# A change to a kernel

A Trainium2 kernel in raw Bass for eight cores. Each change is traced through the code before it is run; then its result is given, and at the end why.

## The inputs

From the reference program:

~~~python
kernel_name = 'mk_macaron_d1_jaxref_1024_dc22c5'
~~~

The reference program's inputs, by name, type and shape, before any split over the cores:

~~~text
L0_attn_x: float32 [2, 8192, 1024]
L0_attn_w_disp: float32 [1024, 256]
L0_attn_b_disp: float32 [256]
L0_attn_w_val: float32 [1024, 1024]
L0_attn_b_val: float32 [1024]
L0_attn_rel_pos_emb: float32 [32, 16]
L0_attn_w_state: float32 [16, 16]
L0_attn_b_state: float32 [16]
L0_attn_w_strain: float32 [16, 16]
L0_attn_b_strain: float32 [16]
L0_attn_w_state_i: float32 [16, 16]
L0_attn_w_state_j: float32 [16, 16]
L0_attn_w_pos: float32 [16, 16]
L0_attn_w_bond_out: float32 [16, 1]
L0_attn_b_bond_out: float32 [1]
L0_attn_w_damage: float32 [16, 16]
L0_attn_b_damage: float32 [16]
L0_attn_w_damage_out: float32 [16, 1]
L0_attn_b_damage_out: float32 [1]
L0_attn_w_cproj: float32 [1024, 1024]
L0_attn_b_cproj: float32 [1024]
L0_ffn_W1: float32 [1024, 4096]
L0_ffn_b1: float32 [4096]
L0_ffn_quantum_phases: float32 [4096]
L0_ffn_quantum_weights_real: float32 [4096]
L0_ffn_quantum_weights_imag: float32 [4096]
L0_ffn_W2: float32 [4096, 1024]
L0_ffn_b2: float32 [1024]
~~~

## The kernel

This version passes the check below. Parts that the changes do not touch are left out, as marked.

~~~python
import math
import numpy as np
import concourse.bass as bass
import concourse.mybir as mybir
from concourse.bass import AP
from concourse.bass_utils import run_bass_kernel_spmd
F32 = mybir.dt.float32
F32R = mybir.dt.float32r
AF = mybir.ActivationFunctionType
AL = mybir.AluOpType
AX = mybir.AxisListType
B, T, C = 2, 8192, 1024
NH, BD, HS, DELTA = 16, 16, 64, 32
# ... lines 14 to 16 left out
NCHUNK, CH = 4, 512
NJT, JT = 4, 128
HB, HALO = 64, 62
XS = HB + CH
QS = XS // 2
TCOL = HALO + CH
KC = C // 128
NU = 32
SLOT = 7 * 512
SROW = NH * 128
# ... lines 27 to 40 left out
class Marks:
# ... lines 42 to 47 left out
    def up(self, name, point=0, by=1):
        self.now[name] = self.now.get(name, 0) + by
        self.table[name, point] = self.now[name]
        return self.sem(name), by
    def dma(self, name, point=0):
        return self.up(name, point, 16)
    def at(self, name, point=0):
        return self.sem(name), self.table[name, point] if self.known else 1
# ... lines 56 to 64 left out
def program(nc, M):
    up, dma, at = M.up, M.dma, M.at
# ... lines 67 to 79 left out
    scratch = nc.dram_tensor("scratch", [NJT * 128 * SROW], F32, kind="Internal")
# ... lines 81 to 85 left out
    wr = SA("wr", 3 * SLOT)
# ... lines 87 to 100 left out
    ones_r = nc.alloc_sbuf_tensor("ones_r", [128, 128], F32R).ap()
    ones_f = SA("ones_f", 128)
    e_rep = SA("e_rep", 32)
    trig, tr_k = SA("trig", 96), SA("tr_k", 96)
    tr_s, tr_c, th = (trig[:, i * 32:(i + 1) * 32] for i in range(3))
    tr_m = tr_k[:, 0:32]
    warm = SA("warm", 2)
    rcol = SA("rcol", 5)
    lnt = SA("lnt", 3 * QS)
    sums = SA("sums", 64)
    ARENA = 32256
    arena = SA("arena", ARENA)
    arena_r = nc.alloc_sbuf_tensor_at(
        "arena_r", [128, ARENA], F32R,
        offset=nc.lookup_mloc(sb["arena"]).addr)
    arena_r, sb["arena_r"] = arena_r.ap(), arena_r
    O_Q, O_LNB, O_H, O_SIN = 0, 4 * 4 * QS, 8064, 10368
    O_MEAN, O_RSTD = 13824, 13824 + XS
    O_S1, O_S5, O_U2, O_U3 = (14976 + i * QS for i in range(4))
    O_ACTS = (16128, 24192)
    O_PRE_B, O_PRE_D, O_ACT_B, O_ACT_D = 0, 2048, 4096, 6144
    O_DISP, O_SQ, O_INVC = 0, 2 * TCOL, 4 * TCOL
    O_WTM, O_WSH = (0, 2048), (4096, 6144)
    O_VAL, O_VALS, O_XN, O_SIG = 8192, 12288, 16384, 25088
    O_ATT, O_QB, O_PB, O_RB = 20992, 25088, 26236, 27384
    O_ST, O_EX, O_BV, O_WBL = 28532, (27136, 27648), 29680, (30704, 31216)
    O_EST = (28532, 31728, 29044, 29680)
    def ar(off, n):
        return arena[:, off:off + n]
    def ar_r(off, n):
        return arena_r[:, off:off + n]
    def grid(name, width, off, *dims):
        return AP(sb[name], off, [[width, 128]] + [list(d) for d in dims])
    def agrid(off, *dims):
        return grid("arena", ARENA, off, *dims)
    def agrid_r(off, *dims):
        return grid("arena_r", ARENA, off, *dims)
    ps = [nc.alloc_psum_tensor("ps%d" % i, [128, 512], F32).ap() for i in range(8)]
    def half_of(key):
        return QS if key[0] in ("a", "ln1", "ln2") and key[1] == 0 else CH // 2
    def x_off(key, kk):
        return kk * XS + (0 if half_of(key) == QS else HB)
    def x_of(key, kk):
        o = x_off(key, kk)
        return x_b[:, o:o + 2 * half_of(key)]
    def x_main(kk):
        return x_b[:, kk * XS + HB:(kk + 1) * XS]
    def xn_of(key, kk):
        o = O_XN + x_off(key, kk)
        return ar(o, 2 * half_of(key))
    def xn_main(kk):
        return ar(O_XN + kk * XS + HB, CH)
    def lnb(kk, which, n):
        return ar_r(O_LNB + kk * 2 * XS + which * XS, n)
    def lnf(kk, which, n):
        return ar(O_LNB + kk * 2 * XS + which * XS, n)
    def slot_of(p, g):
        return (g + (NU if p[0] == "a" else 0)) % 3
    def set_of(p, g):
        if p[0] == "a":
            return 4 * ((g + 1) % 2)
        return 4 * (((g + 1) if g >= 28 and p[1] < NCHUNK - 1 else g) % 2)
    def before(p, g):
        return (p, g - 1) if g > 0 else (("b", p[1] - 1), NU - 1) if p[0] == "a" and p[1] else None
    def hidden(p, g):
        f, b, r = UNITS[g]
        return O_H + (r % 2) * 2 * XS
    def rhs(p, g, typ, kt):
        nh = half_of(p)
        f, b, r = UNITS[g]
        base = O_Q if f == "f1" else O_ACTS[b % 2]
        return ar(base + typ * 4 * QS + kt * nh, nh)
    def f1_index(b, r):
        return UNITS.index(("f1", b, r))
    def sh3(off, at0, n, shift=0):
        return agrid(off + at0 + shift, (TCOL, 2), (1, n))
    def halves(off):
        return agrid(off, (CH, 2), (1, CH))
    def val(j, lo, n):
        return ar(O_VAL + j * C + lo, n)
    def vals(j, lo, n):
        return ar(O_VALS + j * C + lo, n)
    def wblock(off, n):
        return wr[:, off:off + n]
    QPR = ((BD_STATE, O_QB), (BD_STRAIN, O_PB), (BD_DAMAGE, O_RB))
    W_DISP = 3584
    W_VAL = [5632 + 512 * i for i in range(10)] + [512 * i for i in range(6)]
    W_CP = [3584, 4608, 2048, 5632, 6656, 7680, 8704, 9728]
    ORDER = (0, 2, 1, 3)
    VT = [(n, j) for n in range(2) for j in range(NJT)]
    VBANK = (0, 1, 3, 1, 0, 2, 3, 6)
    def val_steps(d):
        d0, first, count = (0, 16, 16) if d < 16 else (16, 32, 8)
        lo = min(count, -(-count * (d - d0) // 15))
        hi = min(count, -(-count * (d - d0 + 1) // 15))
        return [((first + k) // 8, (first + k) % 8) for k in range(lo, hi)]
    VAL_END = [max([d for d in range(DELTA) if (t, KC - 1) in val_steps(d)], default=-1)
               for t in range(8)]
    def in_place(key):
        return key[0] == "ln1" and key[1] > 0
    QC = CH // 2
    def folded(key):
# ... lines 203 to 208 stand in the diff
    def tensor_program(pe):
        def stats(key, base):
            nh = half_of(key)
            for kk in ((0, 6, 7) if folded(key) else range(KC)):
                if kk == 0 and folded(key):
                    pe.wait_ge(*at("sum_x", key))
                else:
                    pe.wait_ge(*at("cast_a" if cast_on_act(key, kk) else "cast_d", (key, kk)))
                for half in range(2):
                    pe.matmul(ps[base + half][:, 0:nh], ones_r,
                              lnb(kk, 0, 2 * nh)[:, half * nh:(half + 1) * nh],
                              start=(kk == 0), stop=(kk == KC - 1))
                if kk == 0 and folded(key):
                    pe.wait_ge(*at("sum_q", key))
                else:
                    pe.wait_ge(*at("square", (key, kk)))
                for half in range(2):
                    mm = pe.matmul(ps[base + 2 + half][:, 0:nh], ones_r,
                                   lnb(kk, 1, 2 * nh)[:, half * nh:(half + 1) * nh],
                                   start=(kk == 0), stop=(kk == KC - 1))
                mm.then_inc(*up("sums", (key, kk)))
        def stats_half(key, half, base):
            nh = half_of(key)
            for kk in (0, 6, 7):
                pe.wait_ge(*(at("sum_x", (key, half)) if kk == 0 else
                             at("cast_d", (key, half, kk))))
                pe.matmul(ps[base + half][:, 0:nh], ones_r,
                          lnb(kk, 0, 2 * nh)[:, half * nh:(half + 1) * nh],
                          start=(kk == 0), stop=(kk == KC - 1))
                pe.wait_ge(*(at("sum_q", (key, half)) if kk == 0 else
                             at("square", (key, half, kk))))
                mm = pe.matmul(ps[base + 2 + half][:, 0:nh], ones_r,
                               lnb(kk, 1, 2 * nh)[:, half * nh:(half + 1) * nh],
                               start=(kk == 0), stop=(kk == KC - 1))
            mm.then_inc(*up("sums", (key, half)))
        def unit(p, g, part="all"):
            f, b, r = UNITS[g]
            nh, w0, s = half_of(p), slot_of(p, g) * SLOT, set_of(p, g)
            first = f == "f1" and b == 0 and r == 0
            def product(a, typ, bank, opens, signal):
                for kt in range(4):
                    mm = pe.matmul(ps[bank][:, 0:nh], wr[:, w0 + a * 512 + kt * 128:
                                                         w0 + a * 512 + (kt + 1) * 128],
                                   rhs(p, g, typ, kt), start=(opens and kt == 0),
                                   stop=(kt == 3), skip_group_check=not opens)
                mm.then_inc(*up(signal, (p, g)))
            def activations(typ):
                if first:
                    ln = ("ln1" if p[0] == "a" else "ln3", p[1])
                    pe.wait_ge(*at("xn", (ln, typ)))
            if part in ("all", "p1"):
                pe.wait_ge(*at("w%d" % slot_of(p, g), (p, g)))
                if f == "f2":
                    pe.wait_ge(*at("act_t", (p, f1_index(b, 3))))
                if p[0] == "a" and p[1] == 0 and g < 2:
                    if g == 1:
                        pe.wait_ge(*at("var", (("ln1", 0), 1)))
                elif p[0] == "a" and g < 2:
                    pe.wait_ge(*at("dve_out", (("b", p[1] - 1), 30 + g)))
                elif p[0] == "b" and g == 0:
                    pe.wait_ge(*at("x_att", (p[1], 1, KC - 2)))
                elif p[0] == "b" and g == 1:
                    pe.wait_ge(*at("var", (("ln3", p[1]), 0)))
# ... lines 272 to 283 left out
            if part in ("all", "rest"):
                if p[0] == "b" and g < 2:
                    pe.wait_ge(*(at("x_att", (p[1], 1, KC - 1)) if g == 0 else
                                 at("var", (("ln3", p[1]), 1))))
# ... lines 288 to 307 left out
        def val_mm(c, t, kk):
# ... lines 309 to 324 left out
            mm = pe.matmul(bank, xn_main(kk)[:, j * 128:(j + 1) * 128],
                           wblock(W_VAL[n * 8 + kk], 512), start=(kk == 0), stop=(kk == KC - 1))
            if kk == KC - 1:
                mm.then_inc(*up("val_mm", (c, t)))
        def estimates(c, j):
            if j >= 2:
                pe.wait_ge(*at("shifted", (c, j - 2)))
            else:
                pe.wait_ge(*at("logit", (c, 3)))
            for i in range(4):
                mm = pe.matmul(ps[j % 2][:, i * 128:(i + 1) * 128],
                               ar(O_EST[i] + j * 128, 128),
                               perm_s[:, (i // 2) * 128:(i // 2 + 1) * 128], start=True, stop=True)
            mm.then_inc(*up("est_mm", (c, j)))
        def turn(c, j, q):
            pe.wait_ge(*at("rd%d%d" % (j % 2, q), (c, j)))
            if (j, q) >= (0, 2):
                jj, qq = (j, q - 2) if q >= 2 else (j - 1, q + 2)
                pe.wait_ge(*at("wbl", (c, jj, qq)))
            for i in range(4):
                tr = pe.transpose(ps[2 + q % 2][:, i * 128:(i + 1) * 128],
                                  ar(O_WSH[j % 2] + (4 * q + i) * 128, 128), iden_s)
            tr.then_inc(*up("sh_t", (c, j, q)))
        def banded(c, j, q):
            bank = ps[4 + (j % 2) * 2 + q // 2]
            pe.wait_ge(*at("wbl", (c, j, q)))
            if q == 0:
                pe.wait_ge(*at("vs%d" % j, c))
            if q % 2 == 0 and j >= 2:
                pe.wait_ge(*at("att", (c, j - 2, q // 2)))
            for i in range(0, 4, 2):
                for b, src in ((0, vals), (1, val)):
                    for odd in range(2):
                        h = 4 * q + i + odd
                        col = ((h // 2) % 4) * 128 + b * 64
                        mm = pe.matmul(bank[odd * 64:(odd + 1) * 64, col:col + 64],
                                       src(j, h * 64, 64),
                                       ar(O_WBL[q % 2] + (i + odd) * 128 + b * 64, 64),
                                       start=True, stop=True)
            mm.then_inc(*up("band_mm", (c, j, q)))
# ... lines 365 to 368 left out
        for c in range(NCHUNK):
# ... lines 370 to 375 left out
            def disp(mi, kk):
                pe.wait_ge(*at("xn2", (c, kk)))
                mm = pe.matmul(ps[mi], wblock(W_DISP + kk * 256 + mi * 128, 128), xn_main(kk),
                               start=(kk == 0), stop=(kk == KC - 1))
                if kk == KC - 1:
                    mm.then_inc(*up("disp_mm", (c, mi)))
            def qpr(i, mi):
                pe.wait_ge(*at("disp_done", (c, mi)))
                pe.matmul(ps[2 + 2 * i + mi], QPR[i][0], ar(O_DISP + mi * TCOL + HALO, CH),
# ... lines 385 to 396 left out
            if c == 0:
                for mi in range(2):
                    for kk in range(KC):
                        mm = pe.matmul(ps[2 + mi][:, 0:HALO],
# ... lines 401 to 403 left out
                    mm.then_inc(*up("disp_mm", ("h", mi)))
                for i, (w, dst) in enumerate(QPR):
# ... lines 406 to 416 left out
            row = O_RSTD + 2 * half_of(key) - CH
            for j in range(NJT):
                mm = pe.matmul(ps[1][:, j:j + 1], arena[0:1, row + j * 128:row + (j + 1) * 128],
                               warm[0:1, 0:1], start=True, stop=True)
            if c == 0:
                mm = pe.matmul(ps[1][0:HB, 4:5], arena[0:1, O_RSTD:O_RSTD + HB], warm[0:1, 0:1],
                               start=True, stop=True)
            mm.then_inc(*up("rcol_mm", c))
# ... lines 425 to 427 left out
            for mi in range(2):
                pe.wait_ge(*at("state", (c, mi)))
                pe.matmul(ps[2 + mi], BD_SI, ar(O_ST + mi * TCOL + HALO, CH), start=True,
                          stop=True).then_inc(*up("si_mm", (c, mi)))
            for mi in range(2):
                pe.matmul(ps[4 + mi], BD_SJ, ar(O_ST + mi * TCOL + HALO, CH), start=True,
# ... lines 434 to 441 left out
            for d in range(DELTA):
# ... lines 443 to 450 left out
                for half in range(2):
                    i = half * 2 + hi
                    gb, gd = grp ^ (2 * half), grp ^ 1 ^ (2 * half)
                    pe.matmul(ps[i][32 * gb:32 * gb + 32, 0:CH], mast_b[:, 3 - dd:35 - dd],
                              act_b[:, half, :], start=(dd == 0), stop=(dd == 3))
                    mm = pe.matmul(ps[4 + i][32 * gd:32 * gd + 32, 0:CH],
                                   mast_d[:, 3 - dd:35 - dd], act_d[:, half, :],
                                   start=(dd == 0), stop=(dd == 3))
                mm.then_inc(*up("logit_mm", (c, d)))
                for t, kk in val_steps(d):
                    val_mm(c, t, kk)
            for kk in range(KC):
                val_mm(c, 5, kk)
            pe.wait_ge(*at("val_out", (c, 4)))
            estimates(c, 0)
            estimates(c, 1)
            for kk in range(KC):
                val_mm(c, 6, kk)
                if kk == 3:
                    estimates(c, 2)
            estimates(c, 3)
            for kk in range(KC):
                val_mm(c, 7, kk)
            if c == 0:
                for n in range(2):
                    for kk in range(KC):
                        mm = pe.matmul(ps[4 + n][0:HB, 0:512], ar(O_XN + kk * XS, HB),
                                       wblock(W_VAL[n * 8 + kk], 512), start=(kk == 0),
                                       stop=(kk == KC - 1))
# ... lines 480 to 493 stand in the diff
                        pe.wait_ge(*at("x_att", (c, half, mo - 2) if mo >= 2 else (c, 0, mo + 6)))
                    for kk in range(KC):
                        mm = pe.matmul(ps[mo % 2][:, 0:QC], wblock(W_CP[mo] + kk * 128, 128),
                                       ar(O_ATT + kk * CH + half * QC, QC), start=(kk == 0),
                                       stop=(kk == KC - 1))
# ... lines 499 to 504 stand in the diff
            unit(("b", c), 0, "p2")
            unit(("b", c), 0, "rest")
            unit(("b", c), 1, "rest")
            p = ("b", c)
            for g in range(2, NU):
                if g == 28 and c < NCHUNK - 1:
                    pe.wait_ge(*at("dve_out", (p, 26)))
                    pe.wait_ge(*at("snap5", (p, 26)))
                    stats(("ln1", c + 1), 0)
                unit(p, g)
    def vector_program(v):
        def done(op):
            op.then_inc(*up("dve_step", "s"))
            v.wait_ge(*M.last("dve_step"))
        def combine_weights(p, g):
            w0 = slot_of(p, g) * SLOT
            def blk(i):
                return wr[:, w0 + i * 512:w0 + (i + 1) * 512]
            v.wait_ge(*at("w%d" % slot_of(p, g), (p, g)))
            done(v.tensor_add(blk(S1), blk(S3), blk(A22)))
            v.tensor_sub(blk(S3), blk(A11), blk(S3))
            done(v.tensor_sub(blk(S2), blk(S1), blk(A11)))
            v.tensor_sub(blk(S4), blk(A12), blk(S2)).then_inc(*up("s_done", (p, g)))
        def average(key, half, base):
            nh = half_of(key)
            v.wait_ge(*at("sums", (key, half if key[0] == "ln3" else KC - 1)))
            done(v.tensor_copy(ar(O_MEAN + half * nh, nh), ps[base + half][:, 0:nh]))
        def variance(key, half, base):
            nh = half_of(key)
            mean, ta = ar(O_MEAN + half * nh, nh), lnt[:, half * QS:half * QS + nh]
            done(v.tensor_mul(ta, mean, mean))
            v.scalar_tensor_tensor(ta, ps[base + 2 + half][:, 0:nh], EPS, ta, AL.add,
                                   AL.subtract).then_inc(*up("var", (key, half)))
        def moments(key, half, base):
            average(key, half, base)
            variance(key, half, base)
        def root(key, half):
            nh = half_of(key)
# ... lines 543 to 548 left out
        def quarter(key, typ, row):
            nh = half_of(key)
            return (agrid(O_Q + typ * 4 * QS, (nh, 4), (1, nh)),
                    agrid(row + (typ % 2) * nh, (0, 4), (1, nh)))
        def centre(key, typ):
            nh = half_of(key)
# ... lines 555 to 562 left out
        def combine_xn(key, typ):
            nh = half_of(key)
# ... lines 565 to 576 left out
        def ln_piece(key, i, base):
            if i == 0:
                moments(key, 0, base)
                if in_place(key):
                    moments(key, 1, base)
# ... lines 582 to 584 left out
                if not in_place(key):
                    moments(key, 1, base)
# ... lines 587 to 600 left out
        def cast(key, kk):
            n = 2 * half_of(key)
            v.tensor_copy(lnb(kk, 0, n), x_of(key, kk)).then_inc(*up("cast_d", (key, kk)))
        def fold_x(key, kk):
            nh = half_of(key)
# ... lines 606 to 610 left out
            total = lnf(0, 0, n)
# ... lines 612 to 617 left out
            if last:
                v.tensor_copy(lnb(0, 0, n), lnf(0, 0, n)).then_inc(*up("sum_x", key))
        def fold_q(key, kk):
            n, last = 2 * half_of(key), kk == 5
            for k in ((0, 1) if kk == 1 else (kk,)):
                v.wait_ge(*at("square", (key, k)))
            done(v.tensor_add(lnf(0, 1, n), lnf(0, 1, n), lnf(kk, 1, n)))
            if last:
                v.tensor_copy(lnb(0, 1, n), lnf(0, 1, n)).then_inc(*up("sum_q", key))
# ... lines 627 to 636 left out
        def hidden_tail(p, g):
            f, b, r = UNITS[g]
            n, h = 2 * half_of(p), hidden(p, g)
# ... lines 640 to 645 left out
        def combine_acts(p, g):
            f, b, r = UNITS[g]
            nh = half_of(p)
# ... lines 649 to 655 left out
        def unit(p, g):
            f, b, r = UNITS[g]
            nh, s = half_of(p), set_of(p, g)
# ... lines 659 to 712 left out
        v.tensor_copy(ones_r, ones_f).then_inc(*up("dve_setup"))
        key = ("ln1", 0)
        for kk in range(KC):
# ... lines 716 to 724 left out
        for c in range(NCHUNK):
# ... lines 726 to 728 left out
            nh = half_of(key)
# ... lines 730 to 749 left out
            row = O_RSTD + 2 * nh - CH
            def displaced(point, mi, n, bank, factor, at0):
                dst = ar(O_DISP + mi * TCOL + at0, n)
                v.wait_ge(*at("disp_mm", (point, mi)))
                done(v.tensor_mul(dst, bank, ar(factor, n)))
                v.tensor_scalar_add(dst, dst, bdisps[:, mi:mi + 1]).then_inc(
                    *up("disp_done", (point, mi)))
            for mi in range(2):
                displaced(c, mi, CH, ps[mi], row, HALO)
# ... lines 759 to 765 left out
            else:
                for i, (w, dst) in enumerate(QPR):
                    op = v.tensor_copy(sh3(dst, 0, HALO), carry[:, i * 2 * HALO:(i + 1) * 2 * HALO]
# ... lines 769 to 771 left out
            for mi in range(2):
                m0 = mi * TCOL
                v.wait_ge(*at("qpr", (c, 0, mi)))
                for i, sft in enumerate((1, 2, 4, 8, 16)):
# ... lines 776 to 791 left out
            for mi in range(2):
                v.wait_ge(*at("si_mm", (c, mi)))
                v.tensor_sub(ar(O_BV + mi * CH, CH), ps[2 + mi],
                             ar(O_PB + mi * TCOL + HALO, CH)).then_inc(*up("bv", (c, mi)))
            for mi in range(2):
                v.wait_ge(*at("sj_mm", (c, mi)))
                pcol = ar(O_PB + mi * TCOL + HALO, CH)
# ... lines 799 to 816 left out
            for i, (w, dst) in enumerate(QPR):
                op = v.tensor_copy(carry[:, i * 2 * HALO:(i + 1) * 2 * HALO]
                                   .rearrange("p (m t) -> p m t", m=2), sh3(dst, CH, HALO))
            op.then_inc(*up("carried", c))
            v.wait_ge(*at("gelu_d", (c, DELTA - 1)))
            for wi in range(2):
                v.memset(ar(O_WTM[wi], SROW), 0.0).then_inc(*up("wtm_zero", (c, wi)))
            for i in ORDER:
                est = ar(O_EST[i], CH)
                v.wait_ge(*at("sig", (c, i)))
                op = v.scalar_tensor_tensor(est, ar(O_SIG + i * CH, CH), -10.0, est, AL.mult, AL.add)
# ... lines 828 to 831 left out
            def shift(j):
# ... lines 833 to 835 left out
                if j >= 2:
                    v.wait_ge(*at("shifted", (c, j - 2)))
# ... lines 838 to 849 left out
                op.then_inc(*up("shifted", (c, j)))
            def weights(j):
# ... lines 852 to 858 left out
                if j > 0:
                    v.wait_ge(*at("w_norm", (c, j - 1)))
                done(v.reciprocal(sums[:, 48:64], sums[:, 32:48]))
                if j >= 2:
                    v.wait_ge(*at("wr%d" % (j - 2), c))
                else:
                    v.wait_ge(*at("wtm_zero", (c, j)))
                for half in range(2):
                    rec = sums[:, 48 + half * 8:56 + half * 8][:, None, :, None].broadcast_to(
                        [128, 2, 8, 16])
                    op = v.tensor_mul(
                        agrid(O_WTM[j % 2] + half * 1024 + 33, (16, 2), (128, 8), (1, 16)),
                        agrid(ex + half * 256, (128, 2), (16, 8), (1, 16)), rec)
                op.then_inc(*up("w_norm", (c, j)))
            def attended(j):
                for half in range(2):
                    v.wait_ge(*at("band_mm", (c, j, 2 * half + 1)))
                    v.tensor_add(
                        agrid(O_ATT + half * 4 * CH + j * 128, (CH, 4), (1, 128)),
                        ps[4 + (j % 2) * 2 + half].rearrange("p (k t) -> p k t", k=4),
                        bvalc[:, half * 4:(half + 1) * 4][:, :, None].broadcast_to([128, 4, 128])
                    ).then_inc(*up("att", (c, j, half)))
            v.wait_ge(*at("logit", (c, 3)))
            shift(0)
            for j in range(NJT):
# ... lines 884 to 893 stand in the diff
                sx, sq = lnf(0, 0, CH)[:, n0:n1], lnf(0, 1, CH)[:, n0:n1]
                v.wait_ge(*at("cp_mm", (c, half, mo)))
                v.scalar_tensor_tensor(xm, ps[mo % 2][:, 0:QC], bcpcol[:, mo:mo + 1], xm, AL.add,
                                       AL.add).then_inc(*up("x_att", (c, half, mo)))
                v.wait_ge(*at("x_att", (c, half, mo)))
                if mo > 5:
                    v.tensor_copy(lnb(mo, 0, CH)[:, n0:n1], xm).then_inc(
                        *up("cast_d", (key, half, mo)))
                elif mo > 0:
                    done(v.tensor_add(sx, x_main(0)[:, n0:n1] if mo == 1 else sx, xm))
                    if mo == 5:
                        v.tensor_copy(lnb(0, 0, CH)[:, n0:n1], sx).then_inc(
                            *up("sum_x", (key, half)))
                if 1 < mo < 7:
                    for k in ((0, 1) if mo == 2 else (mo - 1,)):
                        v.wait_ge(*at("square", (key, half, k)))
                    done(v.tensor_add(sq, sq, lnf(mo - 1, 1, CH)[:, n0:n1]))
                    if mo == 6:
                        v.tensor_copy(lnb(0, 1, CH)[:, n0:n1], sq).then_inc(
# ... lines 913 to 918 stand in the diff
            centre(key, B11)
            residual(1, 2)
            root(key, 0)
            scale(key, B11)
            residual(1, 3)
            centre(key, B21)
            residual(1, 4)
            scale(key, B21)
            residual(1, 5)
            combine_weights(("b", c), 0)
            residual(1, 6)
            residual(1, 7)
            moments(key, 1, 4)
            centre(key, B12)
            root(key, 1)
            scale(key, B12)
            combine_xn(key, T1)
            centre(key, B22)
            scale(key, B22)
            for typ in (T2, T3, T4):
                combine_xn(key, typ)
            for g in range(NU):
                unit(("b", c), g)
    def scalar_program(a):
        def square(key, kk, src):
            n = 2 * half_of(key)
            dst = lnf(kk, 1, n) if folded(key) and kk < 6 else lnb(kk, 1, n)
            if in_place(key):
                dst = dst.rearrange("p (a b) -> p a b", a=2)
            a.activation(dst, src, AF.Square).then_inc(*up("square", (key, kk)))
        def roots(key, halves_of=(0, 1)):
            nh = half_of(key)
            if 0 in halves_of:
                a.activation(warm[:, 1:2], warm[:, 0:1], AF.Ln)
            for half in halves_of:
                r = ar(O_RSTD + half * nh, nh)
                a.wait_ge(*at("var", (key, half)))
                a.activation(r, lnt[:, half * QS:half * QS + nh], AF.Ln).then_inc(
                    *up("ln", (key, half)))
                a.wait_ge(*at("ln", (key, half)))
                a.activation(r, r, AF.Exp, scale=-0.5).then_inc(*up("root", (key, half)))
        def q_tile(key, kk):
            nh = half_of(key)
            return agrid(O_Q + (kk // 4) * 8 * QS + (kk % 4) * nh, (4 * QS, 2), (1, nh))
        def ln_in(key, kk):
            if key[0] == "ln1":
                nh = half_of(key)
                a.wait_ge(*at("xq%d" % (kk // 4), key[1]))
                if kk > 5:
                    a.copy(agrid_r(O_LNB + kk * 2 * XS, (nh, 2), (1, nh)),
                           q_tile(key, kk)).then_inc(*up("cast_a", (key, kk)))
                square(key, kk, q_tile(key, kk))
            else:
                a.wait_ge(*at("dve_out", (("a", key[1]), 28 + kk // 2)))
                if cast_on_act(key, kk):
                    a.copy(lnb(kk, 0, 2 * half_of(key)), x_of(key, kk)).then_inc(
                        *up("cast_a", (key, kk)))
                square(key, kk, x_of(key, kk))
        def unit(p, g):
            f, b, r = UNITS[g]
            nh, s, prev = half_of(p), set_of(p, g), before(p, g)
            tail = prev is not None and UNITS[prev[1]][0] == "f1"
            if tail:
                pf, pb, pr = UNITS[prev[1]]
                h, n = hidden(*prev), 2 * half_of(prev[0])
# ... lines 984 to 993 left out
            a.copy(ar(O_S1, nh), ps[s][:, 0:nh]).then_inc(*up("snap1", (p, g)))
            if tail:
                ph = half_of(prev[0])
# ... lines 997 to 1005 left out
            a.copy(ar(O_S5, nh), ps[s + 2][:, 0:nh]).then_inc(*up("snap5", (p, g)))
            if f == "f1":
                a.wait_ge(*at("p2", (p, g)))
                a.copy(ar(hidden(p, g), nh), ps[s][:, 0:nh]).then_inc(*up("c11", (p, g)))
        for kk in range(1, KC, 2):
            load_x0(a, kk)
        a.wait_ge(*at("dve_setup"))
        for kk in range(KC):
            a.wait_ge(*at("x0_%d" % kk))
            square(("ln1", 0), kk, x_of(("ln1", 0), kk))
        a.wait_ge(*at("trig_arg"))
        a.activation(trig[:, 0:64], trig[:, 0:64], AF.Sin).then_inc(*up("trig"))
        roots(("ln1", 0))
        a.wait_ge(*at("trig_done"))
        for c in range(NCHUNK):
# ... lines 1021 to 1028 left out
            roots(key)
            if c == 0:
                for i, (w, dst) in enumerate(QPR):
                    for mi in range(2):
                        a.wait_ge(*at("qpr_mm", ("h", i, mi)))
                        a.copy(ar(dst + mi * TCOL, HALO), ps[(4, 6, 2)[i] + mi][:, 0:HALO]
                               ).then_inc(*up("qpr", ("h", i, mi)))
            for i, (w, dst) in enumerate(QPR):
                for mi in range(2):
                    a.wait_ge(*at("qpr_mm", (c, i, mi)))
                    a.copy(ar(dst + mi * TCOL + HALO, CH), ps[2 + 2 * i + mi]).then_inc(
# ... lines 1040 to 1045 left out
            def bond_out(i):
                a.wait_ge(*at("logit_mm", (c, 15 if i % 2 == 0 else 31)))
                a.activation(ar(O_EST[i], CH), ps[i], AF.Identity,
# ... lines 1049 to 1057 left out
            if c == 0:
                a.copy(rcol[0:HB, 4:5], ps[1][0:HB, 4:5])
            a.copy(rcol[:, 0:4], ps[1][:, 0:4]).then_inc(*up("rcol", c))
# ... lines 1061 to 1074 left out
                    val_out(1)
                for t in range(2, 5):
                    if VAL_END[t] == d - 1:
                        val_out(t)
                if d == 16:
                    bond_out(0)
                    bond_out(2)
            def exponentials(j):
                ex = ar(O_EX[j % 2], 512)
                a.wait_ge(*at("shifted", (c, j)))
                a.activation(ex, ex, AF.Exp).then_inc(*up("exp", (c, j)))
            bond_out(1)
            bond_out(3)
            a.wait_ge(*at("carried", c))
            for i in ORDER:
                a.activation(ar(O_SIG + i * CH, CH), ps[4 + i], AF.Sigmoid,
                             bias=bdmgor).then_inc(*up("sig", (c, i)))
            if VAL_END[4] == DELTA - 1:
                val_out(4)
            val_out(5)
            exponentials(0)
            exponentials(1)
# ... lines 1097 to 1125 stand in the diff
                unit(p, g)
                if 24 <= g < 28 and c < NCHUNK - 1:
                    for kk in (2 * (g - 24), 2 * (g - 24) + 1):
                        ln_in(("ln1", c + 1), kk)
                if g == 28 and c < NCHUNK - 1:
                    roots(("ln1", c + 1))
    def sync_program(sp):
        def load_unit(p, g):
            f, b, r = UNITS[g]
            if p[0] == "b" and g < 3:
                sp.wait_ge(*(at("val_mm", (p[1], 7)) if g == 0 else
                             at("cp_mm", (p[1], 1, (1, 6)[g - 1]))))
            elif g >= 3:
                sp.wait_ge(*at("p4", (p, g - 3)))
            elif p[1] > 0:
                sp.wait_ge(*at("p4", (("b", p[1] - 1), 29 + g)))
            s = slot_of(p, g)
            sp.dma_start(wblock(s * SLOT, 2048), (w1u if f == "f1" else w2u)[4 * b + r]).then_inc(
                *dma("w%d" % s, (p, g)))
        def load_wval(c, i):
            n, kk = i // 8, i % 8
            sp.dma_start(wblock(W_VAL[i], 512),
                         wval[kk * 128:(kk + 1) * 128, n * 512:(n + 1) * 512]).then_inc(
                *dma("wv%d" % i, c))
        def load_wcp(c, mo):
            sp.dma_start(wblock(W_CP[mo], 1024), wcpre[mo]).then_inc(*dma("wcp%d" % mo, c))
        for kk in range(0, KC, 2):
            load_x0(sp, kk)
            if kk == 2:
                sp.dma_start(cpack_s, din["cpack"].ap()).then_inc(*dma("consts"))
        for g in range(3):
            load_unit(("a", 0), g)
        for c in range(NCHUNK):
            p = ("a", c)
            for g in range(3 if c == 0 else 0, NU):
                load_unit(p, g)
            sp.wait_ge(*at("p4", (p, 29)))
            sp.dma_start(wblock(W_DISP, 2048), wdispT.ap()).then_inc(*dma("wdisp", c))
            for i in range(16):
                if i == 3:
                    sp.wait_ge(*at("p4", (p, 30)))
                elif i == 10:
                    sp.wait_ge(*at("p4", (p, 31)))
                load_wval(c, i)
            sp.wait_ge(*at("disp_mm", (c, 1)))
            if c == 0:
                sp.wait_ge(*at("disp_mm", ("h", 1)))
            load_wcp(c, 0)
            load_wcp(c, 1)
            if c > 0:
# ... lines 1176 to 1185 stand in the diff
                    if j >= 2:
                        sp.wait_ge(*at("sh_t", (c, j - 2, q)))
                    for b in range(2):
                        sp.dma_start(ar(O_WSH[j % 2] + q * 512, 512)[b * 64:(b + 1) * 64],
# ... lines 1190 to 1208 stand in the diff
        def done(op):
            op.then_inc(*up("pool_step", "s"))
            g.wait_ge(*M.last("pool_step"))
        def load_q(c):
            nh, t0 = CH // 2, 128 + c * CH
            for typ in (B11, B12, B21, B22):
                g.dma_start(agrid(O_Q + typ * 4 * QS, (nh, 4), (1, nh)),
                            AP(xT, (typ // 2) * 512 * (128 + TC) + t0 + (typ % 2) * nh,
                               [[128 + TC, 128], [128 * (128 + TC), 4], [1, nh]])).then_inc(
                    *dma("xq%d" % (typ // 2), c))
        g.wait_ge(*at("consts"))
        done(g.tensor_copy(tr_s, tr_th))
        done(g.tensor_scalar_add(tr_c, tr_th, HPI))
        done(g.tensor_scalar_mul(th, b1h, 0.1))
        done(g.tensor_add(th, th, tr_th))
        done(g.tensor_scalar(tr_k, trig, 1.0 / TWOPI, ROUND, AL.mult, AL.add))
        done(g.tensor_scalar(tr_k, tr_k, -ROUND, -TWOPI, AL.add, AL.mult))
        done(g.tensor_add(trig, trig, tr_k))
        g.tensor_scalar(trig, trig, PI, -PI, AL.min, AL.max).then_inc(*up("trig_arg"))
        g.wait_ge(*at("trig_arg"))
        g.wait_ge(*at("trig"))
        done(g.tensor_mul(tr_c, tr_c, kq))
# ... lines 1231 to 1242 left out
        for c in range(NCHUNK):
            g.wait_ge(*at("p4", (("a", c), NU - 1)))
            g.dma_start(ar(O_INVC, TCOL - 31), din["invc"][c]).then_inc(*dma("invc", c))
            if c > 0:
                g.wait_ge(*at("xn2", (c, KC - 1)))
                g.wait_ge(*at("vc", c - 1))
                g.dma_start(vals(0, 0, C)[0:64], vcarry).then_inc(*dma("vs0", c))
            for t in range(8):
                n, j = VT[t]
                g.wait_ge(*at("val_out", (c, t)))
                g.dma_start(vals(j, n * 512, 512)[64:128], val(j, n * 512, 512)[0:64]).then_inc(
                    *dma("vs%d" % j, c))
                if j < NJT - 1:
                    g.dma_start(vals(j + 1, n * 512, 512)[0:64],
                                val(j, n * 512, 512)[64:128]).then_inc(*dma("vs%d" % (j + 1), c))
                else:
                    if c > 0:
                        g.wait_ge(*at("vs0", c))
                    g.dma_start(vcarry[:, n * 512:(n + 1) * 512],
                                val(j, n * 512, 512)[64:128]).then_inc(*dma("vc", c))
# ... lines 1263 to 1265 left out
            for i in range(4):
                g.wait_ge(*at("dve_out", (("b", c), 28 + i)))
                for kk in (2 * i, 2 * i + 1):
                    g.dma_start(out_d[kk * 128:(kk + 1) * 128, c * CH:(c + 1) * CH],
                                x_main(kk)).then_inc(*dma("out%d" % kk, c))
            for kk in range(KC):
                g.wait_ge(*at("out%d" % kk, c))
                if c < NCHUNK - 1:
                    g.dma_start(x_main(kk), xT[kk * 128:(kk + 1) * 128,
                                               128 + (c + 1) * CH:128 + (c + 2) * CH]).then_inc(
                        *dma("xb%d" % kk, c + 1))
# ... lines 1277 to 1290 left out
def kernel(**inputs):
# ... lines 1292 to 1298 left out
    def units(w, halves):
        u = np.empty((16, 128, 4, 4, 128), np.float32)
        for i in range(16):
            (ca, cb), (ra, rb) = halves(i)
            for q, (col, rows) in enumerate(((ca, ra), (ca, rb), (cb, rb), (cb, ra))):
# ... lines 1304 to 1322 left out
    for half in range(2):
# ... lines 1324 to 1326 left out
    for kk in range(KC):
# ... lines 1328 to 1368 left out
    for core in range(NCORE):
# ... lines 1370 to 1381 left out
        if kchunk == 0:
# ... lines 1383 to 1388 left out
            tok = np.arange(-31, CH)
# ... lines 1390 to 1392 left out
        m["cpack"] = pack.copy()
# ... lines 1394 to 1400 left out
    for core in range(NCORE):
# ... lines 1402 to 1404 left out
~~~

## The check

Each version is built for the chip and then run in the instruction-level simulator with its race detector on. The run must end, and the outputs must be finite and agree with the reference within bounds. A version can fail by a data race, a semaphore race, a deadlock, NaN or inf, wrong values, a read of memory that it has not written, or a refusal by the build. The simulator fills memory that was never written with NaN and refuses most reads of bytes that still belong to an earlier tile.

## Change 1, to the kernel above

~~~diff
--- before.py
+++ after.py
@@ -203,6 +203,10 @@
         return key[0] == "ln3" or in_place(key)
     def cast_on_act(key, kk):
         return in_place(key) or (key[0] == "ln2" and kk < 6)
+    def scr_out(eng, c, j):
+        eng.wait_ge(*at("w_norm", (c, j)))
+        eng.dma_start(AP(scratch, j * 128 * SROW, [[SROW, 128], [1, SROW]]),
+                      ar(O_WTM[j % 2], SROW)).then_inc(*dma("wr%d" % j, c))
     def load_x0(eng, kk):
         eng.dma_start(x_of(("a", 0), kk), xT[kk * 128:(kk + 1) * 128, 128 - HB:128 + CH]).then_inc(
             *dma("x0_%d" % kk))
@@ -480,14 +484,7 @@
                     mm.then_inc(*up("valh_mm", n))
                 pe.wait_ge(*at("valh_out", 1))
             pe.wait_ge(*at("val_out", (c, 7)))
-            steps = [(j, q) for j in range(NJT) for q in range(4)]
-            for i, (j, q) in enumerate(steps):
-                turn(c, j, q)
-                if i > 0:
-                    banded(c, *steps[i - 1])
-            banded(c, NJT - 1, 3)
-            pe.wait_ge(*at("att", (c, NJT - 1, 1)))
-            for half in range(2):
+            def project(half):
                 for mo in range(KC):
                     pe.wait_ge(*at("wcp%d" % mo, c))
                     if half or mo >= 2:
@@ -499,6 +496,18 @@
                     mm.then_inc(*up("cp_mm", (c, half, mo)))
                     if half and mo == 0:
                         stats_half(("ln3", c), 0, 4)
+            steps = [(j, q) for j in range(NJT) for q in range(4)]
+            for i, (j, q) in enumerate(steps):
+                turn(c, j, q)
+                if i > 0:
+                    banded(c, *steps[i - 1])
+                if i == 8:
+                    pe.wait_ge(*at("shifted", (c, NJT - 1)))
+                    pe.wait_ge(*at("att", (c, 1, 1)))
+                    project(0)
+            banded(c, NJT - 1, 3)
+            pe.wait_ge(*at("att", (c, NJT - 1, 1)))
+            project(1)
             stats_half(("ln3", c), 1, 4)
             unit(("b", c), 0, "p1")
             unit(("b", c), 1, "p1")
@@ -884,10 +893,9 @@
                 if j + 1 < NJT:
                     shift(j + 1)
                 weights(j)
-            for j in range(NJT):
-                attended(j)
+            attended(0)
+            attended(1)
             key = ("ln3", c)
-            v.wait_ge(*at("vc", c))
             def residual(half, mo):
                 n0, n1 = half * QC, (half + 1) * QC
                 xm = x_main(mo)[:, n0:n1]
@@ -913,6 +921,8 @@
                             *up("sum_q", (key, half)))
             for mo in range(KC):
                 residual(0, mo)
+            attended(2)
+            attended(3)
             residual(1, 0)
             residual(1, 1)
             moments(key, 0, 4)
@@ -1097,29 +1107,38 @@
             exponentials(2)
             val_out(6)
             exponentials(3)
+            scr_out(a, c, 2)
+            scr_out(a, c, 3)
             val_out(7)
             if c == 0:
                 for n in range(2):
                     a.wait_ge(*at("valh_mm", n))
                     a.activation(vals(0, n * 512, 512)[0:HB], ps[4 + n][0:HB, :], AF.Copy,
                                  scale=rcol[0:HB, 4:5]).then_inc(*up("valh_out", n))
-            for j in range(NJT):
+            def turned(j, q):
+                a.wait_ge(*at("sh_t", (c, j, q)))
+                if (j, q) >= (0, 2):
+                    jj, qq = (j, q - 2) if q >= 2 else (j - 1, q + 2)
+                    a.wait_ge(*at("band_mm", (c, jj, qq)))
+                a.copy(ar(O_WBL[q % 2], 512), ps[2 + q % 2]).then_inc(*up("wbl", (c, j, q)))
+            key = ("ln3", c)
+            def squares(half, mo):
+                dst = (lnf if mo < 6 else lnb)(mo, 1, CH)[:, half * QC:(half + 1) * QC]
+                a.wait_ge(*at("x_att", (c, half, mo)))
+                a.activation(dst, x_main(mo)[:, half * QC:(half + 1) * QC], AF.Square
+                             ).then_inc(*up("square", (key, half, mo)))
+            for j in range(2):
                 for q in range(4):
-                    a.wait_ge(*at("sh_t", (c, j, q)))
-                    if (j, q) >= (0, 2):
-                        jj, qq = (j, q - 2) if q >= 2 else (j - 1, q + 2)
-                        a.wait_ge(*at("band_mm", (c, jj, qq)))
-                    a.copy(ar(O_WBL[q % 2], 512), ps[2 + q % 2]).then_inc(*up("wbl", (c, j, q)))
-            key = ("ln3", c)
-            a.wait_ge(*at("vc", c))
-            for half in range(2):
-                for mo in range(KC):
-                    dst = (lnf if mo < 6 else lnb)(mo, 1, CH)[:, half * QC:(half + 1) * QC]
-                    a.wait_ge(*at("x_att", (c, half, mo)))
-                    a.activation(dst, x_main(mo)[:, half * QC:(half + 1) * QC], AF.Square
-                                 ).then_inc(*up("square", (key, half, mo)))
-                    if half and mo == 2:
-                        roots(key, (0,))
+                    turned(j, q)
+            turned(2, 0)
+            for mo in range(KC):
+                squares(0, mo)
+            for j, q in [(2, 1), (2, 2), (2, 3)] + [(3, q) for q in range(4)]:
+                turned(j, q)
+            for mo in range(KC):
+                squares(1, mo)
+                if mo == 2:
+                    roots(key, (0,))
             roots(key, (1,))
             p = ("b", c)
             for g in range(NU):
@@ -1176,10 +1195,6 @@
                 sp.wait_ge(*at("val_mm", (c, 3)))
                 for mo in (3, 4, 5, 6):
                     load_wcp(c, mo)
-            def scr_out(j):
-                sp.wait_ge(*at("w_norm", (c, j)))
-                sp.dma_start(AP(scratch, j * 128 * SROW, [[SROW, 128], [1, SROW]]),
-                             ar(O_WTM[j % 2], SROW)).then_inc(*dma("wr%d" % j, c))
             def scr_in(j):
                 sp.wait_ge(*at("wr%d" % j, c))
                 for q in range(4):
@@ -1190,19 +1205,17 @@
                                      AP(scratch, (2 * j + b) * 64 * SROW + q * 512,
                                         [[SROW - 1, 64], [1, 512]])).then_inc(
                             *dma("rd%d%d" % (j % 2, q), (c, j)))
-            scr_out(0)
-            scr_out(1)
+            scr_out(sp, c, 0)
+            scr_out(sp, c, 1)
             scr_in(0)
             scr_in(1)
-            scr_out(2)
-            scr_out(3)
-            scr_in(2)
-            scr_in(3)
             sp.wait_ge(*at("val_mm", (c, 7)))
             if c == 0:
                 sp.wait_ge(*at("valh_mm", 1))
             for mo in ((2, 3, 4, 5, 6, 7) if c == 0 else (2, 7)):
                 load_wcp(c, mo)
+            scr_in(2)
+            scr_in(3)
             for g in range(NU):
                 load_unit(("b", c), g)
     def gpsimd_program(g):
~~~

### Trace

1. Hunks in order.
 - `scr_out(eng, c, j)` becomes a shared helper: `w_norm`, DRAM `scratch`, `O_WTM[j % 2]`, semaphores `wr0`..`wr3`.
 - PE: the projection becomes `project(half)`. Half 0 is issued at i == 8, after `turn(2,0)` and `banded(1,3)`; half 1 after all of `banded`. Banks ps[0], ps[1].
 - DVE: `attended(0)`, `attended(1)`, residuals of half 0, then `attended(2)`, `attended(3)`. `v.wait_ge(*at("vc", c))` is removed.
 - ACT: issues `scr_out` 2 and 3. `squares(0, mo)` moves between `turned(2,0)` and `turned(2,1)`. `a.wait_ge(*at("vc", c))` is removed.
 - SP: `scr_out` 2 and 3 leave; `scr_in(2)` and `scr_in(3)` come after the wcp loads.

2. `scr_out` on ACT. It waits `w_norm` (c,2) and (c,3), then issues a DMA. Each j has its own `wr%d`, so moving two of them does not mix increments. `weights(2)` waits `wr0` and `weights(3)` waits `wr1`, both still issued by SP with no ACT dependence. `exponentials(3)` precedes on ACT and needs `shifted` 3, which DVE issues before `weights(2)`. No cycle here. The Trainium skill allows DMAs from the ACT queue.

3. Does `project(0)` hang? mo = 0 and 1 need `wcp0` and `wcp1`, loaded early. mo >= 2 needs `x_att` (0, mo-2). DVE gives those after `attended(0)` and `attended(1)`, whose last `band_mm` is (1,3), issued on PE just before. `wcp2` and `wcp7` are loaded before `scr_in(2)`; they depend on `val_mm` 7 and, at c == 0, on `valh_mm` 1, both earlier on PE. But `turn(2,0)` needs `rd00`, which comes from `scr_in(2)` after those loads; nothing in them depends on `turn(2,0)`. ACT reaches `squares(0,0)` after `turned(2,0)`, whose waits are `sh_t` (2,0) and `band_mm` (1,2), both issued before `project(0)`. The chain closes without a cycle.

4. Banks of `project(0)`: ps[0] and ps[1]. `estimates` used ps[j % 2], read by `shift`; PE now waits `shifted` (c, 3), which on in-order DVE follows the earlier shifts. `turn` uses ps[2] and ps[3], `banded` ps[4] to ps[7]. `stats_half(key, 0, 4)` writes ps[4] and ps[6], but only inside `project(1)` after `att` (3,1). These banks are separated.

5. SBUF ranges, now that half 0 runs amid the turns. XS = 64 + 512 = 576, QS = 288, so `O_LNB` = 16 * 288 = 4608. `lnb(kk, which)` starts at 4608 + kk * 1152 + which * 576. The band buffers are `O_WSH = (4096, 6144)`, each 2048 long; val(j) at 8192 + 1024j; vals(j) at 12288 + 1024j. The layer-norm area 4608..13824 thus lies over both WSH buffers, all of val and part of vals. Before the change, PE waited `att` (c, NJT-1, 1) before any projection, so all turns and bands were over by the first `x_att`. Does anything separate them now?

6. DVE's accumulation. `sx` for half 0 is `lnf(0, 0, CH)[:, 0:256]` = 4608..4864. At mo == 1 it is written by `done(v.tensor_add(sx, ...))`, after `cp_mm` (c,0,1). Meanwhile `scr_in(2)` writes `ar(O_WSH[0] + q*512, 512)`: q = 1 covers 4608..5120. That DMA is ordered after `wr2` and `sh_t` (0,1) only. The PE chain before `cp_mm` (c,0,1) contains `turn(2,0)`, which waits `rd00`: the q = 0 piece only. `rd01` for (c,2) is first waited on in `turn(2,1)`, issued after `project(0)`. So the DMA write to 4608..5120 and the DVE write to 4608..4864 have no ordering. SP issues the `rd00` piece before the `rd01` piece, so its completion does not imply the other's and `rd00` cannot stand in for `rd01`.

7. ACT squares. `squares(0,0)` writes 5184..5440, inside the q = 2 piece 5120..5632 of `scr_in(2)`; `rd02` has no waiter earlier. `squares(0,1)` writes 6336..6592, inside WSH[1] q = 0 (6144..6656), the target of `scr_in(3)`, whose `rd10` is waited in `turn(3,0)` much later. Both pairs are unordered too.

8. The removed `vc` waits. `vcarry` is filled by a Pool-issued DMA reading val(3)[64:128], 11264..12288, after `val_out` (c,7). `cast_d` for mo = 6 of half 0 is written by DVE at 4608 + 6912 = 11520..11776, and `squares(0,6)` at 12096..12352. The paths reaching them are `val_out` 7, turns, `cp_mm`, `x_att`; none of those printed waits on `vc`. Another unordered read and write pair.

9. Values even where order exists. `squares(0,5)` writes 10944..11200, columns 704 to 960 of val(2), heads 11 to 14. `banded(2,2)` and `banded(2,3)` read those heads, and wait `wbl` (2,2) and (2,3), which ACT issues after all of `squares(0, ...)`. They therefore take squares of x for values: finite and wrong. Likewise `turn(2,1)` can read `sx` for band weights.

10. Remaining places: `key = ("ln3", c)` is bound before ACT uses it, operand shapes of the squares are as before, and no new space is taken. None fails the build.

11. Weighing. Clobbered heads give wrong sums at the end of the run, but the unordered pairs of steps 6 to 8 exist on every schedule and come under the race detector in the first chunk, before outputs are compared. The forecast is a data race, most plainly the `scr_in(2)` or `scr_in(3)` DMA into WSH against half 0's layer-norm scratch, with wrong values behind it.

Verdict before the run: it fails with a data race (chance of passing: 2 in 100).

### Result

The version failed with a data race.

~~~text
RaceCondition: Single-core race (core 0)
WRITE(arena) without proper synchronization with prior op WRITE(arena) that updates s_rd02 to 48, but this WRITE only waited on s_rd02 >= 32. The prior op is SDMA packets on HWDGE queue of SP (qSPDynamicHW) engines 0,1,2,3,4,5,6,7,8,9,10,11,12,13,14,15 (#84 on engine 0).
Prior Instruction I-26910 :  SP DMACopy out=[dt.float32@arena_set+5120:[[32256, 64], [1, 512]]] in=[dt.float32@scratch_set+525312:[[2047, 64], [1, 512]]] queue=qSPDynamicHW mode=Copy oob_is_err=True cce_op=AluOpType.bypass single_packet=False ant_dge_precooked=False  update:S[s_rd02]+=16
Current Instruction I-22913 : ACT Activation out=[dt.float32@arena_set+5184:[[32256, 128], [1, 256]]] in=[dt.float32@x_b_set+64:[[4608, 128], [1, 256]], 0, 1, 0] func=ActivationFunctionType.Square  update:S[s_square]++1
~~~

## Trying a fix

Step 7 found this: ACT's Square at 5184 meets SP's rd02 write at 5120, count 48 against 32 waited. Half 0's scratch needs dead bytes: O_XN, read out by val_mm, and O_SIG. Step 8's missing vc waits return before half 1, guarding later reuse of val(3).

~~~diff
--- before.py
+++ after.py
@@ -204,4 +204,12 @@
     def cast_on_act(key, kk):
         return in_place(key) or (key[0] == "ln2" and kk < 6)
+    def ln3_off(kk, which, half):
+        base = O_SIG + (kk - 6) * CH if which == 0 and kk > 5 else (
+            O_XN + (kk if which else KC) * CH)
+        return base + half * QC
+    def lnb3(kk, which, half):
+        return ar_r(ln3_off(kk, which, half), QC)
+    def lnf3(kk, which, half):
+        return ar(ln3_off(kk, which, half), QC)
     def scr_out(eng, c, j):
         eng.wait_ge(*at("w_norm", (c, j)))
@@ -238,10 +246,10 @@
                              at("cast_d", (key, half, kk))))
                 pe.matmul(ps[base + half][:, 0:nh], ones_r,
-                          lnb(kk, 0, 2 * nh)[:, half * nh:(half + 1) * nh],
+                          lnb3(kk, 0, half),
                           start=(kk == 0), stop=(kk == KC - 1))
                 pe.wait_ge(*(at("sum_q", (key, half)) if kk == 0 else
                              at("square", (key, half, kk))))
                 mm = pe.matmul(ps[base + 2 + half][:, 0:nh], ones_r,
-                               lnb(kk, 1, 2 * nh)[:, half * nh:(half + 1) * nh],
+                               lnb3(kk, 1, half),
                                start=(kk == 0), stop=(kk == KC - 1))
             mm.then_inc(*up("sums", (key, half)))
@@ -900,5 +908,5 @@
                 n0, n1 = half * QC, (half + 1) * QC
                 xm = x_main(mo)[:, n0:n1]
-                sx, sq = lnf(0, 0, CH)[:, n0:n1], lnf(0, 1, CH)[:, n0:n1]
+                sx, sq = lnf3(0, 0, half), lnf3(0, 1, half)
                 v.wait_ge(*at("cp_mm", (c, half, mo)))
                 v.scalar_tensor_tensor(xm, ps[mo % 2][:, 0:QC], bcpcol[:, mo:mo + 1], xm, AL.add,
@@ -906,17 +914,17 @@
                 v.wait_ge(*at("x_att", (c, half, mo)))
                 if mo > 5:
-                    v.tensor_copy(lnb(mo, 0, CH)[:, n0:n1], xm).then_inc(
+                    v.tensor_copy(lnb3(mo, 0, half), xm).then_inc(
                         *up("cast_d", (key, half, mo)))
                 elif mo > 0:
                     done(v.tensor_add(sx, x_main(0)[:, n0:n1] if mo == 1 else sx, xm))
                     if mo == 5:
-                        v.tensor_copy(lnb(0, 0, CH)[:, n0:n1], sx).then_inc(
+                        v.tensor_copy(lnb3(0, 0, half), sx).then_inc(
                             *up("sum_x", (key, half)))
                 if 1 < mo < 7:
                     for k in ((0, 1) if mo == 2 else (mo - 1,)):
                         v.wait_ge(*at("square", (key, half, k)))
-                    done(v.tensor_add(sq, sq, lnf(mo - 1, 1, CH)[:, n0:n1]))
+                    done(v.tensor_add(sq, sq, lnf3(mo - 1, 1, half)))
                     if mo == 6:
-                        v.tensor_copy(lnb(0, 1, CH)[:, n0:n1], sq).then_inc(
+                        v.tensor_copy(lnb3(0, 1, half), sq).then_inc(
                             *up("sum_q", (key, half)))
             for mo in range(KC):
@@ -924,4 +932,5 @@
             attended(2)
             attended(3)
+            v.wait_ge(*at("vc", c))
             residual(1, 0)
             residual(1, 1)
@@ -1124,5 +1133,5 @@
             key = ("ln3", c)
             def squares(half, mo):
-                dst = (lnf if mo < 6 else lnb)(mo, 1, CH)[:, half * QC:(half + 1) * QC]
+                dst = (lnf3 if mo < 6 else lnb3)(mo, 1, half)
                 a.wait_ge(*at("x_att", (c, half, mo)))
                 a.activation(dst, x_main(mo)[:, half * QC:(half + 1) * QC], AF.Square
@@ -1136,4 +1145,5 @@
             for j, q in [(2, 1), (2, 2), (2, 3)] + [(3, q) for q in range(4)]:
                 turned(j, q)
+            a.wait_ge(*at("vc", c))
             for mo in range(KC):
                 squares(1, mo)
~~~

The eleven ln3 pieces of 512 columns take 16384..20992 and 25088..26112, outside WSH, val, vals, ATT and WBL. Their old readers finish before cp_mm (0,0), and both halves' statistics finish before the activations reuse the space. Counts stay the same, and vc needs only val_out and Pool copies. The main risk is a left-out line of the root, centre or scale helpers that uses the old LNB area, or a hidden reader of XN. Chance of passing: 82 in 100.

The patched version passed the check.

The patched version passes: its scratch leaves WSH and val, which cures the fault and keeps `project(0)` among the turns. It was not run on a chip. The `vc` waits stand before half 1, though that half's scratch is no longer in val. Among the writes they guard is the copy of `ln_in` for the next chunk's `ln1`: for kk = 6 it writes 11520..12032, inside val(3). No run tested the waits alone. The forecast's "`vc` needs only `val_out` and Pool copies" leaves waits out: Pool waits `p4` of the a phase first in every chunk, and for c > 0 `xn2` and the previous chunk's `vc` too.

## Why change 1 failed

The rule is the one in the message, and the Trainium skill's DMA page agrees: only a DMA's full completion count shows that its data landed. Before change 1, `pe.wait_ge(*at("att", (c, NJT - 1, 1)))` stood ahead of every projection, so all turns and bands were over. With `project(0)` at i == 8, nothing waits for the `rd02` load of (c, 2) before the Square writes. A chip would be harmed: if the DMA lands last the squares are lost, and if the Square lands last the band weights are.

The trace in hindsight. Steps 6 and 7 decided it.

Step 2, "with no ACT dependence", says too much: both wait `w_norm`, and `weights` uses the `ex` that ACT's `exponentials` writes. Those exponentials stand before `scr_out` on ACT, so there is still no cycle.

Step 6, "ordered after `wr2` and `sh_t` (0,1) only": SP had also waited `val_mm` (c, 7).

Step 7, "`rd02` has no waiter earlier": `turn(0, 2)` waits it at 32. It is for (c, 2) that none waits by then.

Step 8, "11264..12288, after `val_out` (c,7)": there are two DMAs, 11264..11776 after `val_out` (c, 3) and 11776..12288 after (c, 7).

The result settles the race in step 7, while steps 8 and 9 were not tested alone. In the patched version the scratch leaves val, and the `vc` waits return before half 1.

To carry over. When a stage is moved ahead of a wait that closed all earlier work, list the columns its scratch writes and check them against each DMA piece still loading and each operand still to be read. A wait on an earlier piece's semaphore, or on an older count of the right one, does not cover the new piece.
